# A change to a kernel

A Trainium2 kernel in raw Bass. Each change is traced through the code before it is run; then its result is given, and at the end why.

## The inputs

The reference program's inputs, by name, type and shape:

~~~text
x: float32 [12500, 256]
src: int32 [212500]
dst: int32 [212500]
L0_gnn_W_l1: float32 [256, 256]
L0_gnn_b1: float32 [256]
L0_gnn_W_r1: float32 [256, 256]
L0_gnn_W_l2: float32 [256, 256]
L0_gnn_b2: float32 [256]
L0_gnn_W_r2: float32 [256, 256]
L0_mix_Wqkv: float32 [768, 256]
L0_mix_ln1_g: float32 [256]
L0_mix_ln1_b: float32 [256]
L0_mix_W1: float32 [256, 256]
L0_mix_b1: float32 [256]
L0_mix_W2: float32 [256, 256]
L0_mix_b2: float32 [256]
L0_mix_ln2_g: float32 [256]
L0_mix_ln2_b: float32 [256]
L0_ffn_W_gat: float32 [256, 16]
L0_ffn_att_src: float32 [4, 4]
L0_ffn_att_dst: float32 [4, 4]
L0_ffn_b_gat: float32 [16]
L0_ffn_ln_gamma: float32 [16]
L0_ffn_ln_beta: float32 [16]
L0_ffn_W1: float32 [4, 256, 512]
L0_ffn_b1: float32 [4, 512]
L0_ffn_W2: float32 [4, 512, 256]
L0_ffn_b2: float32 [4, 256]
L0_ffn_edge_index: int32 [2, 131072]
~~~

## The kernel

This version passes the check below. Parts that the changes do not touch are left out, as marked.

~~~python
from contextlib import ExitStack
import concourse.bass as bass
import numpy as np
from concourse import mybir
F32 = mybir.dt.float32
BF16 = mybir.dt.bfloat16
I32 = mybir.dt.int32
F16 = mybir.dt.float16
ALU = mybir.AluOpType
ACT = mybir.ActivationFunctionType
AX = mybir.AxisListType
P = 128
D = 256
N = 12500
T = -(-N // P)
NP = T * P
# ... lines 17 to 31 left out
RB1, RB2 = 2, 1
# ... lines 33 to 79 left out
    def __init__(self, sem, unit=1, ahead=1):
        self.sem, self.unit, self.ahead = sem, unit, ahead
# ... lines 82 to 84 left out
    def done(self, t):
        return self.sem, (t + 1 + self.ahead) * self.unit
    def before(self, t):
        assert self.ahead
        return self.sem, (t + self.ahead) * self.unit
# ... lines 90 to 94 left out
def build(nc, io, out, kinds, upto=9):
    ctx = ExitStack()
    with ctx:
# ... lines 98 to 113 left out
        table = [scratch(f"message_rows{i}", (NP, D), F32) for i in range(2)]
# ... lines 115 to 136 left out
        pos0 = sbuf(ctx, "pos", [P, SB + T * RB * (RB1 + RB2)], I32)
# ... lines 138 to 144 left out
        def tile_rows(ap, w):
            return ap.rearrange("(t p) d -> t p d", p=P)[bass.ds(w, 1)].rearrange("t p d -> (t p) d")
# ... lines 147 to 163 left out
        bMM = psum(early, "bMM")
        bQ = psum(early, "bQ")
        bKC = psum(early, "bKC")
# ... lines 167 to 170 left out
        bKV = bKC[:, 0:2 * (P + 1)]
        bC = bKC[:, 2 * (P + 1):2 * (P + 1) + T]
        iota_p = bKC[:, 2 * (P + 1) + T:2 * (P + 1) + T + P]
        with ExitStack() as a:
# ... lines 175 to 181 left out
            us = sbuf(a, "us", [P, 2, D], F32)
            rs = sbuf(a, "rs", [P, 2, D], F32)
# ... lines 184 to 212 left out
            A = steps("a", ["xn", "xnT", "xTs", "ur", "rev", "onehot"])
# ... lines 214 to 219 left out
            bUR = [bMM, bS[0]]
# ... lines 221 to 225 left out
            with nc.Block() as block:
                @block.sync
                def _(sp):
# ... lines 229 to 242 left out
                    with sp.Fori(0, T) as t:
# ... lines 244 to 247 left out
                        sp.dma_start(tile_rows(own[0], t), flat(rs[:, bass.ds(t % 2, 1), :])).then_inc(AD["stR"].sem, 16)
# ... lines 249 to 252 left out
                        sp.dma_start(tile_rows(table[0], t), flat(us[:, bass.ds(t % 2, 1), :])).then_inc(AD["stU"].sem, 16)
# ... lines 254 to 269 left out
                def _(act):
# ... lines 271 to 273 left out
                    act.activation(ident16[:], c("ident"), ACT.Copy).then_inc(setup, 1)
# ... lines 275 to 281 left out
                    def turned(t):
                        act.wait_ge(*A["xnT"].done(t))
                        act.wait_ge(*A["ur"].before(t))
                        act.activation(flat(xT[:]), bT[:, 0:D], ACT.Copy).then_inc(A["xTs"].sem, 1)
                    def evict(t, i):
                        act.wait_ge(*A["rev"].done(t))
                        act.wait_ge(*AD["stU"].before2(t))
                        act.activation(us[:, i, :], bUR[i][:, 0:D], ACT.Copy).then_inc(A["uev"].sem, 1)
                    def turn(t, i, more):
                        turned(t)
                        if more:
# ... lines 293 to 297 left out
                    turn(1, 1, True)
                    with act.Fori(1, T // 2 - 1) as t2:
                        turn(t2 * 2, 0, True)
                        turn(t2 * 2 + 1, 1, True)
                    turn(T - 2, 0, True)
                    turn(T - 1, 1, False)
                    evict(T - 1, 1)
                @block.tensor
                def _(pe):
                    for s in ("xnT", "ur", "hist"):
# ... lines 308 to 311 left out
                    pe.matmul(bC[:, 0:T], zeros16[:, 0:P], zeros16[:, 0:T], start=True, stop=False, skip_group_check=True)
                    with pe.Fori(0, T // 2) as t2:
                        for i in range(2):
                            t = t2 * 2 + i
# ... lines 316 to 321 left out
                            for k in range(HB):
                                last = pe.matmul(bC[:, 0:T], Olo[:, i, :, k], Ohi[:, i, :, k], start=False, stop=False, skip_group_check=True)
# ... lines 324 to 328 left out
                            last.then_inc(A["ur"].sem, 1)
# ... lines 330 to 334 left out
                def _(dve):
# ... lines 336 to 379 left out
                    def evict(t, i, more):
                        dve.wait_ge(*A["ur"].done(t))
                        dve.wait_ge(*AD["stR"].before2(t))
                        dve.tensor_tensor(rs[:, i], bUR[i][:, D:2 * D], r("gnn_b1"), ALU.add).then_inc(A["rev"].sem, 1)
                        if more:
# ... lines 385 to 390 left out
                    with dve.Fori(0, T // 2 - 1) as t2:
                        for i in range(2):
                            evict(t2 * 2 + i, i, True)
# ... lines 394 to 474 left out
        def extra_rounds(eng, seen, over, body):
            with eng.If(over > 0):
                with eng.Fori(0, (over + (P * KX - 1)) // (P * KX)) as k:
# ... lines 478 to 483 left out
        def gather_sync(sp, G, prefix):
# ... lines 485 to 488 left out
            def stage(i, w, turn):
                at = sp.value_load(wtab[0:1, bass.ds(w, 1)], min_val=0, max_val=GE)
                if turn is not None:
                    for g in range(NG):
                        sp.wait_ge(G["landed"][i][g], turn * KG * 16)
# ... lines 494 to 506 left out
                def body(k, n):
                    sp.wait_ge(*G["xused"].before(n))
                    sp.sem_inc(G["sp_go"], 1)
                    sp.reg_mov(at_round, sp.snap(at + k * (P * KX) + P * K))
                    place = sp.snap(at_round, min_val=0, max_val=GE)
                    sp.dma_start(G["xsrc"][:], edges("gnn_src", place, KX)).then_inc(G["xhave_src"], 16)
                    sp.dma_start(G["xdst"][:], edges("gnn_dst", place, KX)).then_inc(G["xhave_dst"], 16)
                    sp.wait_ge(G["xhave_src"], (n + 1) * 16)
                    sp.wait_ge(G["xhave_dst"], (n + 1) * 16)
                    sp.sem_inc(G["sp_go"], 1)
# ... lines 517 to 520 left out
            with sp.Fori(1, T // 2) as t2:
                for i in range(2):
                    stage(i, t2 * 2 + i, t2)
                    extra(t2 * 2 + i - 1)
# ... lines 525 to 527 left out
        def gather_pool(pool, G, tab, prefix):
# ... lines 529 to 532 left out
            def body(k, n):
                pool.wait_ge(G["xhave_src"], (n + 1) * 16)
                pool.sem_inc(G["go"], 1)
                for x in range(KX):
                    gather(G["xring"][:, x, 0:D], G["xsrc"][:, x:x + 1], G["xlanded"])
            pool.wait_ge(G["ones_s"], 1)
            with pool.Fori(0, T // 2) as t2:
                for i in range(2):
                    w = t2 * 2 + i
# ... lines 542 to 569 left out
            def body(k, n):
                dve.wait_ge(G["xhave_dst"], (n + 1) * 16)
                dve.wait_ge(*G["xused"].before(n))
                dve.tensor_scalar(G["xrel"][:], G["xdst"][:], c("wbase")[:, bass.ds(w, 1)], None, ALU.add).then_inc(G["xrel_s"], 1)
                dve.wait_ge(G["xrel_s"], n + 1)
                dve.tensor_tensor(G["xhot"][:], c("iota").unsqueeze(1).broadcast_to([P, KX, P]),
                                  G["xrel"][:].unsqueeze(2).broadcast_to([P, KX, P]), ALU.is_equal).then_inc(G["xhot_s"], 1)
            extra_rounds(dve, seen, over, body)
        def add_rows(pe, hot, row, first_one):
            return pe.matmul(bAGG[:, 0:D + 1], hot, row, start=first_one, stop=False, skip_group_check=True)
        def aggregate(pe, G, w, i, turn, g):
# ... lines 581 to 583 left out
            pe.wait_ge(G["landed"][i][g], (turn + 1) * KG * 16)
# ... lines 585 to 587 left out
        def aggregate_end(pe, G, seen, w, over):
            def body(k, n):
                pe.wait_ge(G["xhot_s"], n + 1)
                pe.wait_ge(G["xlanded"], (n + 1) * KX * 16)
                for x in range(KX):
                    last = add_rows(pe, G["xhot"][:, x, :], G["xring"][:, x, :], False)
                last.then_inc(G["xused"].sem, 1)
            extra_rounds(pe, seen, over, body)
            pe.matmul(bAGG[:, D:D + 1], zeros16[:, 0:P], zeros16[:, 0:1], start=False, stop=True, skip_group_check=True)\
# ... lines 597 to 602 left out
        def over_windows(eng, body):
            with eng.Fori(0, T - 2) as w:
                body(w, w + 1, True)
            body(T - 2, T - 1, False)
            body(T - 1, None, False)
# ... lines 608 to 642 left out
        def rank_count(pe, R, b, w, between=None):
            B, s = R["b"][b], R["b"][b]["s"]
            pe.wait_ge(*s["hot"].done(w))
            pe.wait_ge(*s["loT"].done(w))
            pe.wait_ge(*s["count"].done(w))
            pe.wait_ge(*(R["b"][b - 1]["s"]["prod"].done(w) if b else R["b"][-1]["s"]["prod"].before(w)))
            for k in range(RB):
                last = pe.matmul(bP[:, k * T:(k + 1) * T], B["loT"][:, k * P:(k + 1) * P], R["count"][:], start=True, stop=True, skip_group_check=True)
            last.then_inc(s["far"].sem, 1)
            if between:
                between()
            for k in range(RB):
                last = pe.matmul(bC[:, 0:T], B["lo"][:, k, :], B["hi"][:, k, :], start=False, stop=False, skip_group_check=True)
            last.then_inc(s["counted"].sem, 1)
        def rank_near(dve, R, b, w, batch):
            B, s = R["b"][b], R["b"][b]["s"]
            dve.wait_ge(*B["row_in"].done(w))
            dve.wait_ge(*s["pos"].before(w))
            for k in range(RB):
                n = (k + 1) * P
                at = k * (k + 1) // 2 * P
                last = dve.scalar_tensor_tensor(B["eq"][:, at:at + n], B["row"][:, 0:n], fdst[:, bass.ds(batch * RB + k, 1)],
                                                c("rankmask")[:, k * RB * P:k * RB * P + n], ALU.is_equal, ALU.mult,
                                                accum_out=B["near"][:, k:k + 1])
            last.then_inc(s["near"].sem, 1)
        def rank_place(dve, R, b, w, batch):
            B, s = R["b"][b], R["b"][b]["s"]
            dve.wait_ge(*s["far"].done(w))
            dve.tensor_tensor(flat(B["prod"][:]), bP[:, 0:RB * T], flat(B["hi"][:]), ALU.mult).then_inc(s["prod"].sem, 1)
            dve.wait_ge(*s["prod"].done(w))
            dve.tensor_reduce(B["far"][:], B["prod"][:], AX.X, ALU.add).then_inc(s["farsum"].sem, 1)
            dve.wait_ge(*s["farsum"].done(w))
            dve.wait_ge(*s["near"].done(w))
            dve.tensor_tensor(pos[:, bass.ds(batch * RB, RB)], B["near"][:], B["far"][:], ALU.add).then_inc(s["pos"].sem, 1)
        def rank_load(act, R, b, w, batch):
            row_go = R["go"]
            B, s = R["b"][b], R["b"][b]["s"]
            act.wait_ge(*s["near"].before(w))
            act.wait_ge(*s["loT"].before(w))
            act.sem_inc(row_go, 1)
            act.dma_start(B["row"][:], io["ffn_dst_rows"][0:1, bass.ds(batch * RB * P, RB * P)].partition_broadcast(P))\
                .then_inc(B["row_in"].sem, 16)
# ... lines 685 to 687 left out
                    "S": sbuf(stack, f"{prefix}place_row", [P, n, 2, P], F16), "parts": Step(sem(f"{prefix}place_parts"), 3),
# ... lines 689 to 709 left out
                dve.tensor_scalar(U["S"][:, k, 0], iota_m[:], U["m"][:, k:k + 1], vhi[:, bass.ds(at + k, 1)], ALU.is_equal, ALU.mult)
                dve.tensor_scalar(U["S"][:, k, 1], iota_m[:], U["m"][:, k:k + 1], vlo[:, bass.ds(at + k, 1)], ALU.is_equal, ALU.mult)\
                   .then_inc(U["made"].sem, 1)
        def sort_put(pe, U, w, ks):
            n = U["n"]
            for k in ks:
                pe.wait_ge(U["made"].sem, w * n + (n + 1 + k))
                for part in range(2):
                    for half in range(2):
                        last = pe.matmul(bS[half][:], U["S"][:, k, part], U["M"][:, k, half * 512:(half + 1) * 512],
                                         start=False, stop=False, skip_group_check=True)
                last.then_inc(U["put"].sem, 1)
        DVE_RANK = ("hot", "count", "low", "loT", "prod", "farsum", "near", "pos")
        PE_RANK = ("far", "counted")
        with ExitStack() as b:
            G = gather_state(b, "b_")
            R = rank_state(b, "b_", RB1)
            U = sort_state(b, "b_", SB)
# ... lines 728 to 739 left out
            kf = sbuf(b, "kf", [P, D], F32)
            vx = sbuf(b, "vx", [P, 2, P + 1], F32)
# ... lines 742 to 744 left out
            us = sbuf(b, "us_b", [P, D], F32)
            rs = sbuf(b, "rs_b", [P, D], F32)
            S = steps("b", ["xs", "xTp", "xT", "kv", "q", "km", "qm", "vx", "ke", "qe", "kf", "qf", "KV", "dg", "rinv", "h0", "h",
                            "hTp", "hT", "ur", "rs", "us"])
            SD = steps("b", ["inx", "inR", "outq", "outU", "outR"], 16)
            b_load = sem("b_load")
            G["evict"] = S["h0"]
            with nc.Block() as block:
                @block.gpsimd
                def _(pool):
                    gather_pool(pool, G, table[0], "b_")
                @block.sync
                def _(sp):
                    sp.dma_start(wkv[:], io["wkv"]).then_inc(b_load, 16)
                    sp.dma_start(wq[:], io["wq"]).then_inc(b_load, 16)
                    gather_sync(sp, G, "b_")
                @block.scalar
                def _(act):
                    for n in ("xs", "xT", "ke", "qe", "h", "hT", "us"):
                        S[n].start(act)
                    for s in SD.values():
                        s.start(act)
                    for B in R["b"]:
                        B["row_in"].start(act)
                    def load_x(t):
                        act.wait_ge(*S["xs"].before(t))
                        act.dma_start(xw[:], tile_rows(io["x"], t)).then_inc(SD["inx"].sem, 16)
                    def load_own(t):
                        act.wait_ge(*S["h0"].before(t))
                        act.dma_start(r1[:], tile_rows(own[0], t)).then_inc(SD["inR"].sem, 16)
                    def normalise(t):
                        act.wait_ge(*S["xTp"].before(t))
                        act.wait_ge(*SD["inx"].done(t))
                        act.activation(xs[:], xw[:], ACT.Identity, bias=nmr[:, bass.ds(t, 1)],
                                       scale=rstd[:, bass.ds(t, 1)]).then_inc(S["xs"].sem, 1)
                    def turned(t):
                        act.wait_ge(*S["xTp"].done(t))
                        act.wait_ge(*S["q"].before(t))
                        act.activation(xT[:], bT[:, 0:D], ACT.Copy).then_inc(S["xT"].sem, 1)
                    def body(w, v, more):
                        if v is not None:
                            load_x(v)
                        act.wait_ge(*S["h0"].done(w))
                        act.wait_ge(*S["hTp"].before(w))
                        act.activation(hh[:], h0[:], ACT.Relu).then_inc(S["h"].sem, 1)
                        if v is not None:
                            load_own(v)
                        act.wait_ge(*S["km"].done(w))
                        act.activation(ke[:], km[:], ACT.Exp).then_inc(S["ke"].sem, 1)
                        act.wait_ge(*S["qm"].done(w))
                        act.activation(qe[:], qm[:], ACT.Exp).then_inc(S["qe"].sem, 1)
                        act.wait_ge(*S["hTp"].done(w))
                        act.activation(hT[:], bT[:, 0:D], ACT.Copy).then_inc(S["hT"].sem, 1)
                        if v is not None:
# ... lines 799 to 815 stand in the diff
                    rank_load(act, R, 1, 0, 1)
                    normalise(0)
                    turned(0)
                    over_windows(act, body)
                    for s in SD.values():
                        act.wait_ge(s.sem, (T + 1) * 16)
                @block.tensor
                def _(pe):
                    for n in ("xTp", "kv", "q", "KV", "hTp", "ur"):
                        S[n].start(pe)
                    rank_start(pe, R, ("far",))
                    R["b"][0]["s"]["counted"].start(pe)
                    gather_start(pe, G)
                    seen = counter(pe, "b_pe_rounds")
                    sort_start(pe, U, ("put",))
                    pe.wait_ge(b_load, 32)
                    n = 2 * (P + 1) + T
                    pe.matmul(bKC[:, 0:n], zeros16[:, 0:P], zeros16[:, 0:n], start=True, stop=False, skip_group_check=True)\
                        .then_inc(R["b"][-1]["s"]["counted"].sem, 1)
                    for half in range(2):
                        pe.matmul(bS[half][:], zeros16[:, 0:P], zeros16[:], start=True, stop=False, skip_group_check=True)
                    def turn_x(t):
                        pe.wait_ge(*S["xs"].done(t))
                        pe.wait_ge(*S["hT"].before(t))
# ... lines 840 to 849 stand in the diff
                        pe.wait_ge(*S["qf"].before(w))
                        for o in range(2):
                            for j in range(2):
                                last = pe.matmul(bQ[:, o * P:(o + 1) * P], wq[:, j, o * P:(o + 1) * P],
                                                 xT[:, j * P:(j + 1) * P], start=(j == 0), stop=(j == 1))
                        last.then_inc(S["q"].sem, 1)
                        if v is not None:
                            aggregate(pe, G, v, i, turn, 0)
                        sort_put(pe, U, w, (0,))
                        if v is not None:
                            aggregate(pe, G, v, i, turn, 1)
                        sort_put(pe, U, w, (1,))
                        pe.wait_ge(*S["h"].done(w))
                        for j in range(2):
                            last = pe.transpose(bT[:, j * P:(j + 1) * P], hh[:, j * P:(j + 1) * P], c("ident"))
                        last.then_inc(S["hTp"].sem, 1)
                        rank_count(pe, R, 0, w)
                        sort_put(pe, U, w, (2,))
                        pe.wait_ge(*S["hT"].done(w))
                        for j in range(2):
                            last = pe.matmul(bMM[:], hT[:, j * P:(j + 1) * P], wlr2[:, j, :], start=(j == 0), stop=(j == 1))
                        last.then_inc(S["ur"].sem, 1)
# ... lines 872 to 897 stand in the diff
                        S[n].start(dve)
                    rank_start(dve, R, DVE_RANK)
# ... lines 900 to 906 stand in the diff
                        dve.wait_ge(*S["dg"].done(w))
                        dve.reciprocal(rinv[:], dg[:]).then_inc(S["rinv"].sem, 1)
                        dve.wait_ge(*S["rinv"].done(w))
                        dve.wait_ge(*SD["inR"].done(w))
                        dve.wait_ge(*S["h"].before(w))
                        dve.scalar_tensor_tensor(h0[:], bAGG[:, 0:D], rinv[:], r1[:], ALU.mult, ALU.add).then_inc(S["h0"].sem, 1)
                        sort_places(dve, U, w, w * SB)
                        sort_make(dve, U, w, w * SB, (0, 1))
                        dve.wait_ge(*S["kv"].done(w))
                        dve.wait_ge(*S["ke"].before(w))
                        dve.tensor_scalar(km[:], bMM[:, 0:D], 0.0, None, ALU.min).then_inc(S["km"].sem, 1)
                        dve.wait_ge(*S["KV"].before(w))
                        dve.tensor_copy(vx[:, :, 0:P], bMM[:, D:2 * D].rearrange("p (a b) -> p a b", a=2))
                        dve.tensor_copy(vx[:, :, P:P + 1], c("real")[:, bass.ds(w, 1)].unsqueeze(1).broadcast_to([P, 2, 1])).then_inc(S["vx"].sem, 1)
                        dve.wait_ge(*S["ke"].done(w))
                        dve.scalar_tensor_tensor(kf[:], bMM[:, 0:D], 0.0, ke[:], ALU.max, ALU.add).then_inc(S["kf"].sem, 1)
# ... lines 923 to 928 stand in the diff
                            dve.wait_ge(*R["b"][-1]["s"]["counted"].before(w))
                            onehots(dve, G, w + 2)
                        rank_base(dve, R, 0, w)
                        dve.wait_ge(*S["qe"].done(w))
                        dve.wait_ge(*SD["outq"].before(w))
                        dve.scalar_tensor_tensor(qf[:], bQ[:, 0:D], 0.0, qe[:], ALU.max, ALU.add).then_inc(S["qf"].sem, 1)
                        rank_hot(dve, R, 1, w, w * RB1 + 1)
# ... lines 936 to 954 stand in the diff
        with ExitStack() as b:
            G = gather_state(b, "c_")
            R = rank_state(b, "c_", RB2)
            U = sort_state(b, "c_", SC)
            SORTED = T * SB
            w1 = sbuf(b, "w1", [P, 2, D], F32)
            w2 = sbuf(b, "w2", [P, 2, D], F32)
            wg = sbuf(b, "wg", [P, 2, 16], F32)
            mb1 = sbuf(b, "mb1", [P, 2], F32)
            def row_buffer(name, n=D):
                return sbuf(b, name, [P, n], F32)
            xw, r2, qT = row_buffer("xw_c", 2 * D), row_buffer("r2"), row_buffer("qT")
            dg, rinv, lg, lx = row_buffer("dg_c", 1), row_buffer("rinv_c", 1), row_buffer("lg"), row_buffer("lx")
            den, rden, tz, s1, a1, x1, x1b = (row_buffer("den", 8), row_buffer("rden", 8), row_buffer("tz"), row_buffer("s1"),
                                              row_buffer("a1"), row_buffer("x1"), row_buffer("x1b"))
            x1T, gT, s2, a2, mix = row_buffer("x1T"), row_buffer("gT"), row_buffer("s2"), row_buffer("a2"), row_buffer("mix")
            x2, x2n, x2nT = row_buffer("x2"), row_buffer("x2n"), row_buffer("x2nT")
            LN = [dict(st=row_buffer(f"lnst{i}", 6), mv=row_buffer(f"lnmv{i}", 2), sd=row_buffer(f"lnsd{i}", 1),
                       rs=row_buffer(f"lnrs{i}", 1), s=steps(f"c_ln{i}", ["st", "mv", "sd", "rs"])) for i in range(3)]
            atp = sbuf(b, "atp", [P, T, 16], F32)
            S = steps("c", ["xs", "t", "den", "rden", "tz", "s1", "a1", "x1", "x1b", "x1Tp", "x1T", "h", "g", "y", "s2", "a2", "mix",
                            "dg", "rinv", "lg", "lx", "x2", "x2n", "x2Tp", "x2T", "gat", "gatev"])
            SD = steps("c", ["inx", "inr", "inq", "outx2", "outT"], 16)
            G["evict"] = S["lg"]
            c_load = sem("c_load")
            s_kv = sem("c_kvbd")
            turns = sem("c_turns")
            s_tab = sem("c_table")
            s_sorted = sem("c_sorted")
            c_out = sem("c_out")
            def norm_stats(dve, i, t, v):
                n = LN[i]
                dve.bn_stats(n["st"][:], v).then_inc(n["s"]["st"].sem, 1)
                dve.wait_ge(*n["s"]["st"].done(t))
                dve.sem_inc(turns, 1)
                dve.bn_aggr(n["mv"][:], n["st"][:]).then_inc(n["s"]["mv"].sem, 1)
            def norm_scale(dve, i, t):
                n = LN[i]
                dve.wait_ge(*n["s"]["sd"].done(t))
                dve.reciprocal(n["rs"][:], n["sd"][:]).then_inc(n["s"]["rs"].sem, 1)
# ... lines 995 to 998 left out
            with nc.Block() as block:
                @block.gpsimd
                def _(pool):
                    gather_pool(pool, G, table[1], "c_")
# ... lines 1003 to 1015 left out
                def _(act):
                    for n in ("xs", "x1T", "g", "x2T"):
                        S[n].start(act)
                    for s in SD.values():
# ... lines 1020 to 1026 left out
                    def load_x(t):
                        act.dma_start(x_at(t), tile_rows(io["x"], t)).then_inc(SD["inx"].sem, 16)
                    def load_q(t):
                        act.dma_start(qT[:], qT_d[bass.ds(t, 1)].rearrange("t p d -> (t p) d")).then_inc(SD["inq"].sem, 16)
                    def load_r(t):
                        act.dma_start(r2[:], tile_rows(own[1], t)).then_inc(SD["inr"].sem, 16)
                    def body(w, v, more):
                        if v is not None:
                            act.wait_ge(*SD["inx"].done(v))
                            act.wait_ge(*S["s1"].before(v))
                            act.activation(xs[:], x_at(v), ACT.Identity, bias=nmr[:, bass.ds(v, 1)],
                                           scale=rstd[:, bass.ds(v, 1)]).then_inc(S["xs"].sem, 1)
                        if w is not None:
                            norm_root(act, 1, w)
                        if v is not None:
                            norm_root(act, 0, v)
                        if w is not None:
                            norm_root(act, 2, w)
                        if v is not None:
                            act.wait_ge(*S["x1Tp"].done(v))
                            act.activation(x1T[:], bT[:, 0:D], ACT.Copy).then_inc(S["x1T"].sem, 1)
                            act.wait_ge(*S["h"].done(v))
                            act.activation(gT[:, 0:P], bMM[:, 0:P], ACT.Gelu, bias=mb1[:, 0:1])
                            act.activation(gT[:, P:2 * P], bMM[:, P:2 * P], ACT.Gelu, bias=mb1[:, 1:2]).then_inc(S["g"].sem, 1)
                        if w is not None:
                            act.dma_start(tile_rows(x2_d, w), x2[:]).then_inc(SD["outx2"].sem, 16)
                            if more:
                                act.wait_ge(*S["lx"].done(w))
                                act.wait_ge(*SD["inx"].done(v))
                                load_x(w + 2)
                        if v is not None:
                            act.wait_ge(*S["lx"].before(v))
                            load_r(v)
                            if w is None or more:
                                act.wait_ge(*S["t"].done(v))
                                load_q(v + 1)
                            if w is not None:
                                rank_load(act, R, 0, v, v + T * RB1)
                        if w is not None:
                            act.wait_ge(*S["x2Tp"].done(w))
                            act.wait_ge(*SD["outT"].before(w))
                            act.activation(x2nT[:], bT[:, 0:D], ACT.Copy).then_inc(S["x2T"].sem, 1)
                            act.wait_ge(*S["x2T"].done(w))
                            act.dma_start(x2nT_d[bass.ds(w, 1)].rearrange("t p d -> (t p) d"), x2nT[:]).then_inc(SD["outT"].sem, 16)
                    act.wait_ge(c_load, 64)
                    load_x(0)
                    act.wait_ge(*SD["inx"].done(0))
                    load_x(1)
                    load_q(0)
                    rank_load(act, R, 0, 0, T * RB1)
                    body(None, 0, False)
                    over_windows(act, body)
                    for s in SD.values():
                        act.wait_ge(s.sem, (T + 1) * 16)
                @block.tensor
                def _(pe):
# ... lines 1083 to 1090 left out
                    def body(w, v, i, turn):
                        over = edges_over(pe, v) if v is not None else None
                        prev = 0 if w is None else w
                        if v is not None:
                            pe.wait_ge(*SD["inq"].done(v))
                            pe.wait_ge(*S["tz"].before(v))
                            for j in range(2):
                                last = pe.matmul(bQ[:, j * (P + 4):(j + 1) * (P + 4)], qT[:, j * P:(j + 1) * P], kvbd[:, j, :],
                                                 start=True, stop=True, skip_group_check=True)
                            last.then_inc(S["t"].sem, 1)
                            aggregate(pe, G, v, i, turn, 0)
                        if w is not None:
                            sort_put(pe, U, w, (0, 1))
                            sort_put(pe, U, w, (2,))
                        if v is not None:
# ... lines 1106 to 1114 left out
                            for o in range(2):
                                for j in range(2):
                                    last = pe.matmul(bMM[:, o * P:(o + 1) * P], w1[:, j, o * P:(o + 1) * P],
                                                     x1T[:, j * P:(j + 1) * P], start=(j == 0), stop=(j == 1))
                            last.then_inc(S["h"].sem, 1)
                            aggregate(pe, G, v, i, turn, 1)
                            if w is not None:
                                sort_put(pe, U, w, (3, 4))
                            pe.wait_ge(*S["g"].done(v))
                            for j in range(2):
                                last = pe.matmul(bMM[:, D:2 * D], gT[:, j * P:(j + 1) * P], w2[:, j, :], start=(j == 0), stop=(j == 1),
                                                 skip_group_check=True)
                            last.then_inc(S["y"].sem, 1)
                        elif w is not None:
                            sort_put(pe, U, w, (3, 4))
                        if w is not None:
                            rank_count(pe, R, 0, w)
# ... lines 1132 to 1135 left out
                        if v is not None:
                            aggregate(pe, G, v, i, turn, 2)
                        if w is not None:
                            sort_put(pe, U, w, (5, 6))
# ... lines 1140 to 1142 left out
                            for j in range(2):
                                last = pe.matmul(bMM[:, 0:16], x2nT[:, j * P:(j + 1) * P], wg[:, j, :], start=(j == 0), stop=(j == 1),
                                                 skip_group_check=True)
# ... lines 1146 to 1149 left out
                    with pe.Fori(0, T // 2 - 1) as t2:
                        body(t2 * 2, t2 * 2 + 1, 1, t2)
                        body(t2 * 2 + 1, t2 * 2 + 2, 0, t2 + 1)
# ... lines 1153 to 1155 left out
                def _(dve):
                    for n in ("den", "rden", "tz", "s1", "a1", "x1", "x1b", "s2", "a2", "mix", "dg", "rinv", "lg", "lx", "x2", "x2n", "gatev"):
                        S[n].start(dve)
                    for n in LN:
                        for k in ("st", "mv", "rs"):
# ... lines 1161 to 1165 left out
                    for j in range(2):
                        at = j * (P + 1)
                        dve.tensor_tensor(kvbd[:, j, 0:P], bKV[:, at:at + P], c("kvmask")[:, 0:P], ALU.mult)
                        last = dve.tensor_tensor(kvbd[:, j, P:P + 4], bKV[:, at + P:at + P + 1].broadcast_to([P, 4]), c("kvmask")[:, P:P + 4], ALU.mult)
                    last.then_inc(s_kv, 1)
                    bq = bQ[:, 0:2 * (P + 4)].rearrange("p (j n) -> p j n", j=2)
                    def body(w, v, more, last):
                        over = edges_over(dve, v) if v is not None else None
                        if w is not None:
# ... lines 1175 to 1177 left out
                            dve.tensor_tensor(s2[:], bMM[:, D:2 * D], x1b[:], ALU.add).then_inc(S["s2"].sem, 1)
                            dve.tensor_scalar(trow1[:, bass.ds(w, 1), 0:16], bMM[:, 0:16].unsqueeze(1), 1.0, None, ALU.mult)\
# ... lines 1180 to 1190 left out
                            dve.wait_ge(*SD["inr"].done(w))
                            dve.scalar_tensor_tensor(lg[:], bAGG[:, 0:D], rinv[:], r2[:], ALU.mult, ALU.add).then_inc(S["lg"].sem, 1)
                            if last is not None:
                                rank_place(dve, R, 0, last, last + T * RB1)
                            rank_hot(dve, R, 0, w, w + T * RB1)
# ... lines 1196 to 1215 left out
                        if w is not None:
                            sort_make(dve, U, w, w * SC + SORTED, (2, 3))
                            dve.wait_ge(*S["lg"].done(w))
                            dve.wait_ge(*SD["inx"].done(w))
                            dve.tensor_tensor(lx[:], lg[:], xw[:, bass.ds((w % 2) * D, D)], ALU.add).then_inc(S["lx"].sem, 1)
                            dve.wait_ge(*S["a2"].done(w))
                            dve.wait_ge(*LN[1]["s"]["rs"].done(w))
                            dve.scalar_tensor_tensor(mix[:], a2[:], LN[1]["rs"][:], r("ln2_b"), ALU.mult, ALU.add).then_inc(S["mix"].sem, 1)
# ... lines 1224 to 1227 left out
                        if w is not None:
                            dve.wait_ge(*S["mix"].done(w))
                            dve.wait_ge(*S["lx"].done(w))
                            dve.wait_ge(*SD["outx2"].before(w))
# ... lines 1232 to 1238 left out
                        if v is not None:
# ... lines 1240 to 1244 left out
                            dve.wait_ge(*LN[0]["s"]["rs"].done(v))
                            dve.scalar_tensor_tensor(x1[:], a1[:], LN[0]["rs"][:], r("ln1_b"), ALU.mult, ALU.add).then_inc(S["x1"].sem, 1)
                        if w is not None:
                            norm_scale(dve, 2, w)
                            sort_make(dve, U, w, w * SC + SORTED, (4,))
                            dve.wait_ge(*LN[2]["s"]["rs"].done(w))
                            dve.wait_ge(*S["x2Tp"].before(w))
                            dve.tensor_scalar(x2n[:], x2[:], LN[2]["mv"][:, 0:1], LN[2]["rs"][:], ALU.subtract, ALU.mult).then_inc(S["x2n"].sem, 1)
# ... lines 1253 to 1258 left out
                        if more:
                            dve.wait_ge(*R["b"][-1]["s"]["counted"].before(w))
                            onehots(dve, G, w + 2)
                        if w is not None:
                            rank_base(dve, R, 0, w)
                            rank_near(dve, R, 0, w, w + T * RB1)
# ... lines 1265 to 1270 left out
                    with dve.Fori(1, T - 2) as w:
# ... lines 1272 to 1274 left out
                    rank_place(dve, R, 0, T - 1, T - 1 + T * RB1)
                    dve.wait_ge(*S["gat"].done(T - 1))
                    dve.tensor_scalar(trow1[:, T:T + 1, 0:16], bMM[:, 0:16].unsqueeze(1), 1.0, None, ALU.mult).then_inc(S["gatev"].sem, 1)
# ... lines 1278 to 1294 left out
        with ExitStack() as b:
# ... lines 1296 to 1317 left out
            SD = [Step(sem(f"d_out{i}"), 16) for i in range(2)]
# ... lines 1319 to 1323 left out
            with nc.Block() as block:
                @block.gpsimd
                def _(pool):
                    with pool.Fori(0, EI) as i:
# ... lines 1328 to 1341 left out
                def _(sp):
# ... lines 1343 to 1348 left out
                    def keep(i, h, more):
# ... lines 1350 to 1354 left out
                        if more:
                            sp.dma_start(idx[h][:], pos0[:, bass.ds((i + 1) * (HALF * HC) + h * HC, HC)]).then_inc(s_idx[h].sem, 16)
                    with sp.Fori(0, EI - 1) as i:
# ... lines 1358 to 1364 left out
                def _(act):
                    for e in range(E):
                        S[f"g{e}"].start(act)
                    for s in SD:
# ... lines 1369 to 1372 left out
                    def body(s, i, more):
                        if more:
                            act.wait_ge(*S[f"h{E - 1}"].before(s))
                            act.sem_inc(act_go, 1)
                            load(s + 1, 1 - i)
                        for e in range(E):
                            act.wait_ge(*S[f"h{e}"].done(s))
                            act.wait_ge(*S[f"y1{e // 2}"].before(s))
                            for f in range(4):
                                last = act.activation(flat(gh[e][:, f]), bH[e % 2][f // 2][:, (f % 2) * D:(f % 2 + 1) * D], ACT.Gelu,
                                                      bias=fb1[:, e * 4 + f:e * 4 + f + 1])
                            last.then_inc(S[f"g{e}"].sem, 1)
                        for k in range(2):
                            act.wait_ge(S[f"Y{k}"].sem, 2 * s + 4)
                            act.sem_inc(act_go, 1)
                            act.dma_start(experts_d[bass.ds(s * 2 + k, 1)].rearrange("t p d -> (t p) d"), Y[k][:]).then_inc(SD[k].sem, 16)
                    load(0, 0)
                    with act.Fori(0, TP // 2) as s2:
# ... lines 1391 to 1395 left out
                    for s in SD:
                        act.wait_ge(s.sem, (TP + 1) * 16)
                @block.tensor
                def _(pe):
# ... lines 1400 to 1426 left out
                    def body(s, i, turn):
                        pe.wait_ge(*SIN[i].done(turn))
                        hidden(s, i, 0)
                        for e in range(E):
                            if e + 1 < E:
                                hidden(s, i, e + 1)
                            expert(s, e)
                    with pe.Fori(0, TP // 2) as s2:
# ... lines 1435 to 1438 left out
                def _(dve):
                    for k in range(2):
                        S[f"Y{k}"].start(dve)
                    with dve.Fori(0, TP) as s:
                        for g in range(2):
                            for k in range(2):
                                if g == 0:
                                    dve.wait_ge(*SD[k].before(s))
# ... lines 1447 to 1452 left out
        with ExitStack() as b:
# ... lines 1454 to 1553 left out
            def node_rounds(eng, body):
                seen = counter(eng, "rounds")
                largest = eng.value_load(etab[0:1, 1:2], min_val=0, max_val=FE)
                with eng.If(largest > L):
                    with eng.Fori(0, T) as t:
                        most = eng.value_load(dtab[0:1, bass.ds(t, 1)], min_val=0, max_val=FE)
                        with eng.If(most > L):
                            with eng.Fori(1, (most + (L - 1)) // L) as k:
                                body(t, k, eng.snap(seen, min_val=0, max_val=FE))
                                eng.reg_add(seen, seen, 1)
            with nc.Block() as block:
                @block.gpsimd
                def _(pool):
                    with pool.Fori(0, turns(pool)) as t4:
# ... lines 1568 to 1577 left out
                def _(act):
# ... lines 1579 to 1581 left out
                    with act.Fori(0, turns(act)) as t4:
# ... lines 1583 to 1586 left out
                def _(dve):
# ... lines 1588 to 1608 left out
                    with dve.Fori(0, turns(dve)) as t4:
# ... lines 1610 to 1618 left out
                    def body(t, k, n):
                        ft, dt_ = first[:, bass.ds(t, 1)], deg[:, bass.ds(t, 1)]
                        for name in ("m", "den", "agg"):
                            dve.wait_ge(*SR[XR][name].before(n))
                        dve.tensor_scalar(ft, ft, float(L), float(FE), ALU.add, ALU.min).then_inc(S["first"].sem, 1)
                        dve.tensor_scalar(dt_, dt_, float(L), None, ALU.subtract).then_inc(S["left"].sem, 1)
                        dve.wait_ge(*S["first"].done(n))
                        dve.tensor_scalar(idx[XR][:], ft, 1.0, None, ALU.mult).then_inc(S[f"idx{XR}"].sem, 1)
                        dve.wait_ge(*S["left"].done(n))
                        for stage in fold(dve, XR, t, n):
                            stage()
# ... lines 1630 to 1641 left out
            mu, vr, sd, rs = (sbuf(b, f"stat_f{i}", [P, T], F32) for i in range(4))
# ... lines 1643 to 1650 left out
            with nc.Block() as block:
                @block.sync
                def _(sp):
                    for k in range(NY):
                        SIN[k].start(sp)
                    with sp.Fori(1, TN) as n:
                        for k in range(NY):
# ... lines 1658 to 1660 left out
                            sp.dma_start(xt[k][:], tile_rows(x2_d, n * NY + k)).then_inc(SIN[k].sem, 16)
                @block.scalar
                def _(act):
# ... lines 1664 to 1669 left out
                    with act.Fori(0, TN) as n:
                        for k in range(NY):
                            act.wait_ge(*SF[k].done(n))
                            act.dma_start(tile_rows(out, n * NY + k), xt[k][:]).then_inc(SOUT[k].sem, 16)
# ... lines 1674 to 1676 left out
                def _(dve):
# ... lines 1678 to 1700 left out
                    link(dve.reciprocal(rs[:], sd[:]))
                    link(dve.tensor_tensor(sc[:], sc[:], wide(rs[:], 16), ALU.mult))
# ... lines 1703 to 1718 left out
                    link(dve.reciprocal(rs[:], mu[:]))
                    link(dve.tensor_tensor(gate[:], gate[:], wide(rs[:], E), ALU.mult))
                    with dve.Fori(0, TN) as n:
# ... lines 1722 to 1782 left out
~~~

## The check

Each version is built for the chip and then run in the instruction-level simulator with its race detector on. The run must end, and the outputs must be finite and agree with the reference within bounds. A version can fail by a data race, a semaphore race, a deadlock, NaN or inf, wrong values, a read of memory that it has not written, or a refusal by the build. The simulator fills memory that was never written with NaN and refuses most reads of bytes that still belong to an earlier tile.

## Change 1, to the kernel above

~~~diff
--- before.py
+++ after.py
@@ -799,17 +799,17 @@
                             normalise(v)
                         act.wait_ge(*S["qf"].done(w))
                         act.dma_start(qT_d[bass.ds(w, 1)].rearrange("t p d -> (t p) d"), qf[:]).then_inc(SD["outq"].sem, 16)
+                        act.wait_ge(*S["ur"].done(w))
+                        act.wait_ge(*SD["outU"].before(w))
+                        act.activation(us[:], bMM[:, 0:D], ACT.Copy).then_inc(S["us"].sem, 1)
+                        act.wait_ge(*S["us"].done(w))
+                        act.dma_start(tile_rows(table[1], w), us[:]).then_inc(SD["outU"].sem, 16)
                         if v is not None:
                             turned(v)
                             rank_load(act, R, 0, v, v * RB1)
+                            rank_load(act, R, 1, v, v * RB1 + 1)
                         act.wait_ge(*S["rs"].done(w))
-                        act.wait_ge(*SD["outU"].before(w))
-                        act.activation(us[:], bMM[:, 0:D], ACT.Copy).then_inc(S["us"].sem, 1)
                         act.dma_start(tile_rows(own[1], w), rs[:]).then_inc(SD["outR"].sem, 16)
-                        act.wait_ge(*S["us"].done(w))
-                        act.dma_start(tile_rows(table[1], w), us[:]).then_inc(SD["outU"].sem, 16)
-                        if v is not None:
-                            rank_load(act, R, 1, v, v * RB1 + 1)
                     load_x(0)
                     load_own(0)
                     rank_load(act, R, 0, 0, 0)
@@ -840,10 +840,16 @@
                         for j in range(2):
                             last = pe.transpose(bT[:, j * P:(j + 1) * P], xs[:, j * P:(j + 1) * P], c("ident"))
                         last.then_inc(S["xTp"].sem, 1)
-                    def body(w, v, i, turn):
+                    def last_places(p):
+                        sort_put(pe, U, p, (3,))
+                        rank_count(pe, R, 1, p)
+                    def body(p, w, v, i, turn):
                         over = edges_over(pe, v) if v is not None else None
+                        if p is not None:
+                            last_places(p)
                         pe.wait_ge(*S["xT"].done(w))
                         pe.wait_ge(*S["us"].before(w))
+                        pe.wait_ge(*S["rs"].before(w))
                         for j in range(2):
                             last = pe.matmul(bMM[:], xT[:, j * P:(j + 1) * P], wkv[:, j, :], start=(j == 0), stop=(j == 1))
                         last.then_inc(S["kv"].sem, 1)
@@ -872,26 +878,26 @@
                         if v is not None:
                             aggregate(pe, G, v, i, turn, 2)
                             turn_x(v)
-                        sort_put(pe, U, w, (3,))
-                        def keys_values():
-                            pe.wait_ge(*S["kf"].done(w))
-                            pe.wait_ge(*S["vx"].done(w))
-                            for j in range(2):
-                                last = pe.matmul(bKV[:, j * (P + 1):(j + 1) * (P + 1)], kf[:, j * P:(j + 1) * P], vx[:, j, :],
-                                                 start=False, stop=False, skip_group_check=True)
-                            last.then_inc(S["KV"].sem, 1)
-                        rank_count(pe, R, 1, w, keys_values)
+                        pe.wait_ge(*S["kf"].done(w))
+                        pe.wait_ge(*S["vx"].done(w))
+                        for j in range(2):
+                            last = pe.matmul(bKV[:, j * (P + 1):(j + 1) * (P + 1)], kf[:, j * P:(j + 1) * P], vx[:, j, :],
+                                             start=False, stop=False, skip_group_check=True)
+                        last.then_inc(S["KV"].sem, 1)
                         if v is not None:
                             aggregate_end(pe, G, seen, v, over)
                     turn_x(0)
                     for g in range(NG):
                         aggregate(pe, G, 0, 0, 0, g)
                     aggregate_end(pe, G, seen, 0, edges_over(pe, 0))
-                    with pe.Fori(0, T // 2 - 1) as t2:
-                        body(t2 * 2, t2 * 2 + 1, 1, t2)
-                        body(t2 * 2 + 1, t2 * 2 + 2, 0, t2 + 1)
-                    body(T - 2, T - 1, 1, T // 2 - 1)
-                    body(T - 1, None, None, None)
+                    body(None, 0, 1, 1, 0)
+                    body(0, 1, 2, 0, 1)
+                    with pe.Fori(1, T // 2 - 1) as t2:
+                        body(t2 * 2 - 1, t2 * 2, t2 * 2 + 1, 1, t2)
+                        body(t2 * 2, t2 * 2 + 1, t2 * 2 + 2, 0, t2 + 1)
+                    body(T - 3, T - 2, T - 1, 1, T // 2 - 1)
+                    body(T - 2, T - 1, None, None, None)
+                    last_places(T - 1)
                 @block.vector
                 def _(dve):
                     for n in ("km", "qm", "vx", "kf", "qf", "dg", "rinv", "h0", "rs"):
@@ -900,7 +906,7 @@
                     sort_start(dve, U, ("parts", "m_s", "made"))
                     hot_start(dve, G, R["b"][-1]["s"]["counted"].before(0))
                     seen = counter(dve, "b_dve_rounds")
-                    def body(w, v, more):
+                    def body(p, w, v, more):
                         over = edges_over(dve, v) if v is not None else None
                         dve.wait_ge(*G["sum"].done(w))
                         dve.tensor_scalar(dg[:], bAGG[:, D:D + 1], 1.0, None, ALU.max).then_inc(S["dg"].sem, 1)
@@ -923,6 +929,8 @@
                         dve.wait_ge(*S["q"].done(w))
                         dve.wait_ge(*S["qe"].before(w))
                         dve.tensor_scalar(qm[:], bQ[:, 0:D], 0.0, None, ALU.min).then_inc(S["qm"].sem, 1)
+                        if p is not None:
+                            rank_place(dve, R, 1, p, p * RB1 + 1)
                         rank_hot(dve, R, 0, w, w * RB1)
                         rank_turned(dve, R, 0, w)
                         if more:
@@ -936,19 +944,23 @@
                         rank_turned(dve, R, 1, w)
                         sort_make(dve, U, w, w * SB, (2, 3))
                         rank_near(dve, R, 0, w, w * RB1)
+                        rank_near(dve, R, 1, w, w * RB1 + 1)
                         rank_place(dve, R, 0, w, w * RB1)
                         rank_base(dve, R, 1, w)
                         dve.wait_ge(*S["ur"].done(w))
                         dve.wait_ge(*SD["outR"].before(w))
                         dve.tensor_tensor(rs[:], bMM[:, D:2 * D], r("gnn_b2"), ALU.add).then_inc(S["rs"].sem, 1)
-                        rank_near(dve, R, 1, w, w * RB1 + 1)
-                        rank_place(dve, R, 1, w, w * RB1 + 1)
                         if v is not None:
                             extra_onehots(dve, G, seen, v, over)
                     onehots(dve, G, 0)
                     onehots(dve, G, 1)
                     extra_onehots(dve, G, seen, 0, edges_over(dve, 0))
-                    over_windows(dve, body)
+                    body(None, 0, 1, True)
+                    with dve.Fori(1, T - 2) as w:
+                        body(w - 1, w, w + 1, True)
+                    body(T - 3, T - 2, T - 1, False)
+                    body(T - 2, T - 1, None, False)
+                    rank_place(dve, R, 1, T - 1, T * RB1 - 1)
         clear_semaphores()
         if upto <= 2:
             return
~~~

### Trace

1. The hunks, in order.
 - ACT `body`: the `us` copy out of `bMM[:, 0:D]` and its store to `table[1]` move above `turned(v)`. They now follow `S["ur"].done(w)` where they used to follow `S["rs"].done(w)`. `rank_load(act, R, 1, ...)` moves above the `rs` wait.
 - PE `body`: new `last_places(p)` holds `sort_put(..., (3,))` and `rank_count(pe, R, 1, p)` for the previous window. A wait on `S["rs"].before(w)` is added before the `bMM` write.
 - PE tail of `body`: the `bKV` matmuls (bank `bKC`) leave the `between` slot of `rank_count(1, w)` and stand alone. The loop is peeled: windows 0 and 1, loop, T-2, T-1, then `last_places(T - 1)`.
 - DVE `body`: gains `p`; `rank_place(1, p)` goes after `qm`.
 - DVE tail: `rank_near(1, w)` goes before `rank_place(0, w)`; the old `rank_place(1, w)` leaves; the loop is peeled.

2. Window coverage. T = ceil(12500/128) = 98.
 - PE: (None,0,1), (0,1,2), then t2 = 1..47. The first trip gives (1,2,3),(2,3,4), the last (93,94,95),(94,95,96). Then (95,96,97), (96,97,None), `last_places(97)`. Every w from 0 to 97 appears once, and every p once.
 - The parity and turn arguments hold: v=1 has i=1, turn 0; v=2 has i=0, turn 1; v=97 has i=1, turn 48 = T//2-1.
 - DVE: 0, then 1..95, 96, 97, then `rank_place(1, 97)` with batch 195 = 97*2+1. This closes.

3. Does deferring batch 1 make a cycle? In body w, DVE's `rank_place(1, p)` waits `far` of p. PE issues that at the top of body w, after `hot`, `loT` and `count` of p and `prod` of batch 0 at p, all of which DVE supplied in body p. `made` for k=3 of p also came in body p. PE needs nothing of DVE's body w before `last_places(p)`. DVE's wait `R["b"][-1]["s"]["counted"].before(w)` is met by the same `last_places(p)`. There is no cycle here.

4. Buffers of batch 1.
 - `rank_near(1, w)` overwrites `B["near"]` and waits `s["pos"].before(w)`, the increment of `rank_place(1, w-1)`, issued earlier in the same body.
 - `rank_place(1, p)` reads `B["hi"]` before `rank_hot(1, w)` in DVE order.
 - `bP` is shared. `rank_count(0, w)` waits `R["b"][-1]["s"]["prod"].before(w)`, which is now `rank_place(1, w-1)` after `qm(w)`. PE issued `kv` and `q` of w before that point, so `qm` can run. This closes.

5. Is `pos` late for the sort? The sort at window w reads four columns starting at `w * SB`, and `pos0` carries SB columns in front, so the sort runs behind the ranking. If `pos` begins after those SB columns and RB equals SB, window 2 sorts batch 1, written by `rank_place(1, 0)` in DVE body 1, ahead of `sort_places` in body 2. The definitions of `pos`, RB and SB are left out, so only this reading can be checked; nothing printed contradicts it.

6. ACT order. `rank_load(1, v)` waits `near` of batch 1 at w, now before `rs` on DVE, and needs no ACT work after it. `turned(v)` needs `xTp(v)`, which PE issues after `ur(w)` and `aggregate(..., 2)`. `us[:]` is rewritten only after `outU.before(w)`. The store reads it after `us.done(w)`. No deadlock and no SBUF overlap appears.

7. `bMM` data. The next write of `bMM` is `kv` of w+1, and PE waits `us.before` and now `rs.before`. `us` used to imply `rs`, and the added wait replaces that. Write after read is covered.

8. `bMM` as a bank. `ur` fills 512 fp32 columns, one 2 KiB bank. ACT reads columns 0:256 after `ur.done(w)`; DVE reads 256:512 after `ur.done(w)`. Before the change, ACT waited `S["rs"].done(w)` first. Now neither waits for the other: DVE's path to `rs` waits on ranking and `outR.before(w)`, and ACT's on `outU.before(w)`. The Trainium skill's page on PSUM says two different engines on one bank and quadrant at once collide, ScalarE read against VectorE read included, at disjoint columns too. Phase A keeps the order: its `evict` on ACT waits `A["rev"].done(t)` before reading `bUR`. So this pair is an unordered bank access; whether the detector counts two reads is not shown.

9. `bKC` as a bank. It holds `bKV` (258 columns), `bC` (98) and `iota_p` (128): 484 fp32 columns, one bank. Before the change, the `bKV` matmuls ran inside `rank_count(1, w)`, after `pe.wait_ge(*s["count"].done(w))` for batch 1. That wait orders them behind the DVE step that makes `R["count"]` for batch 1, `rank_base(dve, R, 1, w)`. Its lines are left out, but the running counts exist only in `bC`, which PE accumulates into, and the count copy must read them.

10. What orders the `bKV` matmuls against `rank_base(1, w)` now? PE waits only `S["kf"].done(w)` and `S["vx"].done(w)` right before them. Taking earlier PE waits of body w:
 - `rank_count(0, w)` waits `hot`, `loT`, `count` of batch 0;
 - `sort_put(U, w, (2,))` waits `made`, which DVE raises in `sort_make(..., (2, 3))`;
 - `hT` and `aggregate` waits concern other steps.
 On DVE, `rank_base(dve, R, 1, w)` comes after `sort_make(..., (2, 3))`, both `rank_near` calls and `rank_place(0, w)`. None of PE's waits reaches it. In the other direction, `rank_base(1, w)` can depend on `counted` of batch 0 at w, which PE raises before the `bKV` matmuls. `S["KV"]` is awaited by DVE only at `S["KV"].before(w)` for the next `vx`. The write and the read are unordered.

11. Is it first met at w = 0? In body(None, 0, 1, ...), PE raises `counted` of batch 0 and goes on through `ur`, `aggregate(..., 2)`, `turn_x(1)` to the `bKV` matmuls. DVE goes through near, place and then `rank_base(1, 0)`, reading `bC`. Both happen in every window up to 97. The columns are disjoint (0:258 against 258:356); the clash is the bank. The Trainium skill's PSUM page lists a TensorE write beside a VectorE read of one bank and quadrant as a collision, disjoint columns included.

12. Does the code treat the bank as the unit elsewhere? DVE waits `R["b"][-1]["s"]["counted"].before(w)` right before `onehots(dve, G, w + 2)`, a gather step that consumes no count. With `iota_p` in `bKC`, a bank guard explains that wait. It still holds: `bKV` of w-1 precedes `last_places(w-1)` on PE, and the next PE write there waits `count` of batch 0 at w.

13. Weighing. Loop trips, the deferred ranking and the buffers close as far as printed. Two orderings were dropped: the `bKV` matmuls against `rank_base(1, w)` on `bKC` (write against read), and the `us` read against the `rs` read on `bMM`. The first ranks higher because one side writes; both are present from window 0. A detector working from ordering should report a PSUM bank conflict in phase b, before any wrong value or hang. The forecast is a data race.

Verdict before the run: it fails with a data race (chance of passing: 6 in 100).

### Result

The version failed with a data race.

~~~text
PsumBankConflict: PSUM bank conflict (core 0): DVE READ(bKC) and the earlier PE WRITE(bKC) both use PSUM bank 4, partitions 0-31, and nothing orders them: the earlier instruction is PE instruction #1648 and engine DVE is only synchronized with PE instructions through #1632.
Prior Instruction I-1531 :  PE Matmult out=[dt.float32@bKC_set+129:[[512, 128], [1, 129]]] in=[dt.float32@vx_set+129:[[258, 128], [1, 129]], dt.float32@kf_set+128:[[256, 128], [1, 128]]] start_tensor_calc=False stop_tensor_calc=False tile_size=(128, 128) tile_position=(0, 0)  update:S[b_KV]++1
Current Instruction I-2406 : DVE TensorTensor wait:S[b_rank0_counted]>=2 out=[dt.float32@b_count_set:[[98, 128], [1, 98]]] in=[dt.float32@bKC_set+258:[[512, 128], [1, 98]], dt.float32@first_set:[[104, 128], [1, 98]]] op=AluOpType.add  update:S[b_rank1_count]++1
~~~

## Trying a fix

Step 10 found it: PE #1648, updating b_KV, writes bKC+129 unordered with DVE's b_rank1_count read at bKC+258. The KV matmuls need batch 1's count wait back. Step 8's bMM pair is the same slip; rs waiting for us keeps the early copy.

~~~diff
--- before.py
+++ after.py
@@ -881,4 +881,5 @@
                         pe.wait_ge(*S["kf"].done(w))
                         pe.wait_ge(*S["vx"].done(w))
+                        pe.wait_ge(*R["b"][1]["s"]["count"].done(w))
                         for j in range(2):
                             last = pe.matmul(bKV[:, j * (P + 1):(j + 1) * (P + 1)], kf[:, j * P:(j + 1) * P], vx[:, j, :],
@@ -950,4 +951,5 @@
                         dve.wait_ge(*S["ur"].done(w))
                         dve.wait_ge(*SD["outR"].before(w))
+                        dve.wait_ge(*S["us"].done(w))
                         dve.tensor_tensor(rs[:], bMM[:, D:2 * D], r("gnn_b2"), ALU.add).then_inc(S["rs"].sem, 1)
                         if v is not None:
~~~

The KV matmuls now follow the batch 1 count read, and the bMM reads run us then rs. DVE reaches that count using only PE work issued before the wait, and ACT reaches us without rs of the same window, so no cycle appears. Both awaited counts are raised by one engine each. The remaining risk is a hidden conflict in left-out helpers after the deferred ranking; a pass is the likelier outcome. Chance of passing: 85 in 100.

The patched version passed the check.

The run confirms that the two added waits together pass the check; the patched version was not run on a chip. It cures the reported fault. The wait of `rs` for `us` was not tested alone, so whether the check needs it stays open. The patch gives up overlap of the `bKV` matmuls with DVE's work up to `rank_base(1, w)`, and of the two `bMM` reads. Another place is `last_places`, with the matmuls after its batch 1 `count` wait.

## Why change 1 failed

Before the change the `bKV` matmuls stood in the `between` slot of `rank_count(pe, R, 1, w, keys_values)`, after `pe.wait_ge(*s["count"].done(w))`, which protected them.

The message reports two accesses to one bank and quadrant that nothing orders. The Trainium skill's PSUM page gives the hazard behind it: a TensorE write and a VectorE read on one bank and quadrant at the same time raise `PSUM_COLLISION`, disjoint columns included. A chip would be harmed if the two overlap in time; not run.

The trace in hindsight. Steps 9 and 10 decided it; they inferred that `rank_base` reads `bC` although its lines are left out, and I-2406 confirms that.

Step 12 is right about the guard it examines: the cited order, "`bKV` of w-1 precedes `last_places(w-1)`", still orders `bKV` before the DVE accesses behind that wait. It does not reach the earlier `rank_base(1, w-1)`, which step 10 found open.

Step 5 rested on unseen definitions. Step 8's second pair, the `us` and `rs` reads of `bMM`, is ordered in the patched version, where DVE also waits `S["us"].done(w)`; whether the checker counts two reads stays open.

To carry over. When matmuls into a packed PSUM bank move out of a routine, list the waits they had there, and check every other engine's access to that bank in the same quadrants, at any column, against the waits left.
